# A change to a kernel

A Trainium2 kernel in Tile for eight cores. Each change is traced through the code before it is run; then its result is given, and at the end why.

## The inputs

From the reference program:

~~~python
kernel_name = 'mk_seq_postln_d1_jaxref_r8_3d908b'
~~~

The reference program's inputs, by name, type and shape, before any split over the cores:

~~~text
L0_attn_x: bfloat16 [4, 1024, 128]
L0_attn_ln_w: bfloat16 [128]
L0_attn_ln_b: bfloat16 [128]
L0_attn_W_in: bfloat16 [128, 512]
L0_attn_conv_w: bfloat16 [256, 1, 4]
L0_attn_conv_b: bfloat16 [256]
L0_attn_W_xproj: bfloat16 [256, 136]
L0_attn_W_dt: bfloat16 [8, 256]
L0_attn_b_dt: bfloat16 [256]
L0_attn_A_log: bfloat16 [256, 64]
L0_attn_D: bfloat16 [256]
L0_attn_W_out: bfloat16 [256, 128]
L0_ffn_router_w: bfloat16 [4, 128, 4]
L0_ffn_router_b: bfloat16 [4, 4]
L0_ffn_ln_g: bfloat16 [4, 4, 128]
L0_ffn_ln_b: bfloat16 [4, 4, 128]
L0_ffn_w1: bfloat16 [4, 4, 128, 512]
L0_ffn_b1: bfloat16 [4, 4, 512]
L0_ffn_w2: bfloat16 [4, 4, 512, 128]
L0_ffn_b2: bfloat16 [4, 4, 128]
~~~

## The kernel

This version passes the check below. Lines that stand in the diff are not repeated here, as marked.

~~~python
from contextlib import ExitStack
import concourse.bass as bass
import concourse.tile as tile
from concourse import mybir
from concourse.replica_groups import get_cc_xor_peer_info
DT = mybir.dt
F32, BF = DT.float32, DT.bfloat16
ALU = mybir.AluOpType
AF = mybir.ActivationFunctionType
AX = mybir.AxisListType
PSUM = bass.MemoryType.PSUM
T = 1024
NW = 34
TP = 1056
EPS = 1e-5
P8 = ("core_a", "core_b")
L0 = "L0_attn_"
LF = "L0_ffn_"
def input_shard_spec():
    return {
        L0 + "x": (P8, None, None),
        L0 + "W_dt": (None, "hbm"),
        L0 + "b_dt": ("hbm",),
        L0 + "A_log": ("hbm", None),
        L0 + "D": ("hbm",),
        L0 + "W_out": ("hbm", None),
    }
def _bc(ap, dim, n):
    a = [list(d) for d in ap.ap]
    a.insert(dim, [0, n])
# ... lines 31 to 47 stand in the diff
    i = {k[len(L0):] if k.startswith(L0) else k[len(LF):]: v for k, v in ins.items() if k.startswith(L0)}
    f = {k[len(LF):]: v for k, v in ins.items() if k.startswith(LF)}
    V, S, G, PE, SY = nc.vector, nc.scalar, nc.gpsimd, nc.tensor, nc.sync
    with ExitStack() as es:
        cst = es.enter_context(tc.tile_pool(name="cst", bufs=1))
        big = es.enter_context(tc.tile_pool(name="big", bufs=1))
        wk = es.enter_context(tc.tile_pool(name="wk", bufs=2))
        pid = nc.partition_id()
        h = pid % 2
        man = ExitStack()
        man.enter_context(tc.manual_schedule(engines={mybir.EngineType.PE, mybir.EngineType.Activation,
                                                      mybir.EngineType.DVE, mybir.EngineType.Pool}))
        x_sb = big.tile([128, 8, 128], BF, name="x_sb")
        xv = i["x"][0].rearrange("(t p) m -> p t m", p=128)
        wxi = big.tile([128, 2, 128], BF, name="wxi")
        wz = big.tile([128, 128], BF, name="wz")
        cw = big.tile([128, 2, 512], BF, name="cw")
        wx = big.tile([128, 2, 136], BF, name="wx")
        wdt = cst.tile([8, 128], BF, name="wdt")
        pp = cst.tile([128, 6], BF, name="pp")
        wout = big.tile([128, 128], BF, name="wout")
        alog = big.tile([128, 64], BF, name="alog")
        Win = i["W_in"]
        cwf = i["conv_w"].rearrange("d o k -> o (d k)")
        def col(eng, k, src):
            eng.dma_start(out=pp[:, k : k + 1], in_=src.rearrange("(d o) -> d o", o=1))
        offs = [h * 128, (1 - h) * 128]
        NL = "natural_log_exp_and_others"
        S.preload_act_table_set(NL)
        SY.dma_start(out=x_sb[:, 0:2], in_=xv[:, 0:2])
        SY.dma_start(out=cw[:, 0, :], in_=cwf[:, bass.ds(offs[0] * 4, 512)].broadcast_to([128, 512]))
        SY.dma_start(out=wxi[:, 0, :], in_=Win[:, bass.ds(offs[0], 128)])
        col(S, 0, i["ln_w"])
        col(S, 1, i["ln_b"])
        SY.dma_start(out=cw[:, 1, :], in_=cwf[:, bass.ds(offs[1] * 4, 512)].broadcast_to([128, 512]))
        SY.dma_start(out=wxi[:, 1, :], in_=Win[:, bass.ds(offs[1], 128)])
        col(SY, 4, i["conv_b"][bass.ds(offs[0], 128)])
        SY.dma_start(out=alog[:], in_=i["A_log"][:, :])
        col(SY, 5, i["conv_b"][bass.ds(offs[1], 128)])
        SY.dma_start(out=wx[:, 0, :], in_=i["W_xproj"][bass.ds(offs[0], 128), :])
        SY.dma_start(out=wx[:, 1, :], in_=i["W_xproj"][bass.ds(offs[1], 128), :])
        SY.dma_start(out=wdt[:], in_=i["W_dt"][:, :])
        col(SY, 2, i["b_dt"])
        SY.dma_start(out=x_sb[:, 2:8], in_=xv[:, 2:8])
        SY.dma_start(out=wz[:], in_=Win[:, bass.ds(h * 128 + 256, 128)])
        col(SY, 3, i["D"])
        SY.dma_start(out=wout[:], in_=i["W_out"][:, :])
        ones = cst.tile([128, 128], BF, name="ones")
        V.memset(ones[:], 1.0)
# ... lines 97 to 103 stand in the diff
        u = big.tile([128, 2, TP], BF, name="u")
        sz = big.tile([128, T], BF, name="sz")
        dl = big.tile([128, TP], BF, name="dl")
        dtu = big.tile([128, TP], BF, name="dtu")
        Cb = big.tile([128, TP, 2], BF, name="Cb")
        yg1 = big.tile([128, TP], BF, name="yg1")
        xnT = big.tile([128, 3 + T], BF, name="xnT")
        V.memset(xnT[:, 0:3], 0.0)
        V.memset(u[:, :, T:], 0.0)
        V.memset(dl[:, T:], 0.0)
        V.memset(dtu[:, T:], 0.0)
        mj = cst.tile([128, 8], F32, name="mj")
        V.reduce_sum(mj[:], ident[:].rearrange("p (g a) -> p a g", a=8), axis=AX.X)
        mg = cst.tile([128, 8], F32, name="mg")
        V.reduce_sum(mg[:], ident[:].rearrange("p (d g a) -> p g d a", d=2, g=8), axis=AX.XY)
        mdh = cst.tile([128, 2], F32, name="mdh")
        V.reduce_sum(mdh[:], ident[:].rearrange("p (d a) -> p d a", d=2), axis=AX.X)
        i64 = cst.tile([128, 64], F32, name="i64")
        V.reduce_sum(i64[:], ident[:].rearrange("p (d r) -> p r d", d=2), axis=AX.X)
        ei = cst.tile([128, 64], F32, name="ei")
        V.memset(ei[:, 32:33], 0.0)
        V.tensor_copy(ei[:, 0:32], i64[:, 0:32])
        V.tensor_copy(ei[:, 33:64], i64[:, 32:63])
        mwq = cst.tile([128, 4], F32, name="mwq")
        V.reduce_sum(mwq[:], ei[:].rearrange("p (w t) -> p w t", t=16), axis=AX.X)
        mtf = cst.tile([128, 16], F32, name="mtf")
        V.reduce_sum(mtf[:], ei[:].rearrange("p (w t) -> p t w", t=16), axis=AX.X)
        mt = cst.tile([128, 16], BF, name="mt")
        V.tensor_copy(mt[:], mtf[:])
        ms1 = cst.tile([128, 1], F32, name="ms1")
        V.tensor_scalar(ms1[:], i64[:, 0:1], -1.0, 1.0, op0=ALU.mult, op1=ALU.add)
        mB0 = cst.tile([128, 4, 2], BF, name="mB0")
        mB1 = cst.tile([128, 4, 2], BF, name="mB1")
        xo = big.tile([128, 4, 128], BF, name="xo")
        snd = big.tile([128, 4, 128], BF, name="snd")
        rcv = big.tile([128, 4, 128], BF, name="rcv")
        res = big.tile([128, 4, 128], BF, name="res")
        every = big.tile([128, 8, 4, 128], BF, name="every")
        dA = [big.tile([128, 2, 64, 32], F32, name=f"dA{k}") for k in range(2)]
        for k in range(2):
            G.memset(dA[k][:, :, :, 0:1], 0.0)
        G.memset(every[:], 0.0)
        ps = es.enter_context(tc.tile_pool(name="ps", bufs=1, space=PSUM))
# ... lines 147 to 169 stand in the diff
        def conv(cs, q, tag):
            n = cs.stop - cs.start
            pc = ps.tile([128, n], F32, name="pc", tag=tag, bufs=2 if tag == "d" else 1)
            for k in range(4):
                PE.matmul(pc[:], wck[:, q, k, :], xnT[:, cs.start + k : cs.stop + k], start=k == 0, stop=k == 3)
            return S.activation(u[:, q, cs], pc[:], AF.Silu, bias=ppf[:, 4 + q : 5 + q])
        def gatez(cs, tag):
# ... lines 177 to 205 stand in the diff
            pC = ps.tile([128, cs.stop - cs.start], F32, name="pC", tag=tag)
            for q in range(2):
                PE.matmul(pC[:], wcx[:, q, :], u[:, q, cs], start=q == 0, stop=q == 1)
# ... lines 209 to 222 stand in the diff
        Ad = big.tile([128, 2, 64], BF, name="Ad")
        for d in range(2):
            G.tensor_scalar(Ad[:, d, :], nA[:], mdh[:, d : d + 1], -1.0, op0=ALU.mult, op1=ALU.mult)
        for g in range(8):
            G.tensor_scalar(Aw[:, g, :], Ad[:].rearrange("p d n -> p (d n)"), mg[:, g : g + 1], None, op0=ALU.mult)
        conv(c0, 0, "d")
        first_silu = conv(c0, 1, "d")
        S.preload_act_table_set(NL)
        mjb = cst.tile([128, 8, 62], BF, name="mjb")
        V.tensor_copy(mjb[:], _bc(mj[:], 2, 62))
# ... lines 233 to 240 stand in the diff
        lgr = big.tile([32, 128], BF, name="lgr")
        b1r = big.tile([128, 512], BF, name="b1r")
        b2r = big.tile([128, 512], BF, name="b2r")
        rw = big.tile([128, 4, 4], BF, name="rw")
        rwf = big.tile([128, 4, 4], F32, name="rwf")
        rb = big.tile([1, 16], BF, name="rb")
        rbf = big.tile([1, 16], F32, name="rbf")
        onef = big.tile([1, 128], F32, name="onef")
        G.memset(onef[:], 1.0)
        lgf = big.tile([128, 2, 16], F32, name="lgf")
        tri = big.tile([128, 4, 4], F32, name="tri")
        identf = cst.tile([128, 128], F32, name="identf")
        id2 = cst.tile([128, 128], BF, name="id2")
        def bd_rows(cp):
            t0 = 62 * cp
            pb = ps.tile([128, 128], F32, name="pb", tag="m", bufs=1)
            for d in range(2):
                for q in range(2):
                    PE.matmul(pb[d * 64 : d * 64 + 64, 0:64], u[:, q, t0 : t0 + 64], wx[:, q, 8:72], start=q == 0, stop=q == 1)
            for d in range(2):
                PE.matmul(pb[d * 64 : d * 64 + 64, 64:128], dtu[:, t0 : t0 + 64], ident[:, d * 64 : d * 64 + 64], start=True, stop=True)
            bd = wk.tile([128, 128], BF, name="bd")
            S.copy(bd[:], pb[:])
            return bd
        def spread_delta(cp, E):
            t0 = 62 * cp
            dB = wk.tile([128, 8, 62], BF, name="dB")
            E.tensor_tensor(dB[:], _bc(dl[:, t0 + 1 : t0 + 63], 1, 8), mjb[:], ALU.mult)
            return dB
        def spread_bd(cp, bd, E1, E2):
            lB = wk.tile([128, 4, 2, 64], BF, name="lB", bufs=3)
            mB = mB0 if cp == 0 else mB1
# ... lines 273 to 279 stand in the diff
            PE.matmul(pa[:, :, 0:62], Aw[:, g, :], dB[:], start=True, stop=True)
            return S.activation(dA[cp % 2][:, :, g * 8 : g * 8 + 8, 1:32].rearrange("p w j s -> p j w s"),
                         pa[:, :, 0:62].rearrange("p j (w s) -> p j w s", w=2), AF.Exp)
        NC = 17
        dBs, LR = {}, {}
        dBs[0] = spread_delta(0, V)
        bd0 = bd_rows(0)
        LR[0] = spread_bd(0, bd0, V, V)
        dBs[1] = spread_delta(1, V)
        for g in range(4):
            decay(0, g, dBs[0])
        bd1 = bd_rows(1)
        LR[1] = spread_bd(1, bd1, G, G)
# ... lines 293 to 300 stand in the diff
                G.tensor_scalar(Dd[:, d, w, :], i64[:], ppf[:, 3:4], mdh[:, d : d + 1], op0=ALU.mult, op1=ALU.mult)
        late = []
        late.append(SY.dma_start(out=xo[:], in_=i["x"][0].rearrange("(t r p) m -> p t r m", p=128, r=2)[:, :, bass.ds(h, 1), :].rearrange("p t r m -> p t (r m)")))
        G.memset(b1r[:], 0.0)
        G.memset(b2r[:], 0.0)
        late.append(SY.dma_start(out=lgr[0:16], in_=f["ln_g"].rearrange("l e h -> (l e) h")))
        late.append(SY.dma_start(out=lgr[16:32], in_=f["ln_b"].rearrange("l e h -> (l e) h")))
        late.append(SY.dma_start(out=b1r[0:16], in_=f["b1"].rearrange("l e f -> (l e) f")))
        late.append(SY.dma_start(out=b2r[0:4], in_=f["b2"].rearrange("l e h -> l (e h)")))
        late.append(SY.dma_start(out=rw[:], in_=f["router_w"].rearrange("l h e -> h l e")))
        late.append(SY.dma_start(out=rb[:], in_=f["router_b"].rearrange("(o l) e -> o (l e)", o=1)))
        w1t = []
        for le in range(16):
            t = wk.tile([128, 512], BF, name="w1t", bufs=4)
            late.append(SY.dma_start(out=t[:], in_=f["w1"][le // 4, le % 4]))
            w1t.append(t)
            late.append(SY.dma_start(out=w2[:, le], in_=f["w2"][le // 4, le % 4].rearrange("(c f) h -> f c h", c=4)))
        for dm in late:
            tc.add_manual_dep(dm.ins, first_silu.ins.name, mybir.DependencyInfo(mybir.DependencyClass.Sync, mybir.DependencyReason.DATA), reason="late load")
        coll = es.enter_context(tc.collective(replica_groups=[list(range(8))], shared_outs=[rcv[:], every[:]], sems=8))
        def moe_consts():
            G.tensor_scalar(b1r[:], b1r[:], 1.0 / 128, None, op0=ALU.mult)
            G.tensor_copy(rwf[:], rw[:])
            G.tensor_copy(identf[:], ident[:])
            G.tensor_scalar(id2[:], ident[:], 2.0, None, op0=ALU.mult)
            G.memset(tri[:], 0.0)
            for e in range(1, 4):
                G.memset(tri[:, e, 0:e], 1e-30)
            G.tensor_copy(rbf[:], rb[:])
            pg = ps.tile([128, 32], BF, name="pg", tag="m")
            PE.transpose(pg[:], lgr[:], ident[0:32, 0:32])
            S.copy(lgf[:].rearrange("p a b -> p (a b)"), pg[:])
            G.tensor_tensor(lgf[:, 1], lgf[:, 1], lgf[:, 0], ALU.subtract)
            G.tensor_scalar(lgf[:, 1], lgf[:, 1], 1.0 / 128, None, op0=ALU.mult)
        lws = {}
        def moe_lw(le):
            lw = wk.tile([128, 128], BF, name="lw")
            G.tensor_scalar(lw[:], ident[:], lgf[:, 0, le : le + 1], lgf[:, 1, le : le + 1], op0=ALU.mult, op1=ALU.add)
            lws[le] = lw
        def moe_prep(le):
            pw = ps.tile([128, 512], F32, name="pw", tag="m")
            PE.matmul(pw[:], lws[le][:], w1t[le][:], start=True, stop=False)
            PE.matmul(pw[:], _ap(ident[:, le : le + 1], [(0, 128)]), b1r[:], start=False, stop=True)
            S.copy(w1p[:, le], pw[:])
        own = big.tile([128, 4, 128], F32, name="own")
        ygs = {}
        def gate(t, E):
            cs = slice(t * 256, t * 256 + 256)
            yg = wk.tile([128, 2, 128], BF, name="yg")
            E.tensor_tensor(yg[:].rearrange("p r m -> p (r m)"), yg1[:, cs], sz[:, cs], ALU.mult)
            ygs[t] = yg
        def send(t):
            yg = ygs[t]
            pq = ps.tile([128, 2, 128], F32, name="pq", tag="m")
            PE.matmul(pq[:, 0, :], yg[:, bass.ds(1 - h, 1), :].rearrange("p r m -> p (r m)"), wout[:], start=True, stop=True)
            PE.matmul(pq[:, 1, :], yg[:, bass.ds(h, 1), :].rearrange("p r m -> p (r m)"), wout[:], start=True, stop=False)
            PE.matmul(pq[:, 1, :], id2[:], xo[:, t, :], start=False, stop=True)
            S.copy(snd[:, t, :], pq[:, 0, :])
            S.copy(own[:, t, :], pq[:, 1, :])
            for arm in tc.SwitchCoreId([mybir.EngineType.Pool]):
                peer = get_cc_xor_peer_info(arm.logical, 1, node_id_4=arm.node_id_4)
                coll.remote_dma(rcv[:, t, :], snd[:, t, :], remote_sem=coll.sems[t], pid=peer.peer_pid,
                                routing_id=peer.peer_routing_id, dma_engine_mask=peer.peer_dma_mask)
                coll.wait_inc(coll.sems[t], bin(peer.peer_dma_mask).count("1"), acquire=[rcv[:, t, :]])
        x1 = big.tile([128, 4, 128], F32, name="x1")
        s6 = big.tile([128, 4, 6], F32, name="s6")
        m2 = big.tile([128, 4, 2], F32, name="m2")
        rs = big.tile([128, 4], F32, name="rs")
        ra = big.tile([128, 4, 128], F32, name="ra")
        def norm1(t, E):
            E.tensor_tensor(ra[:, t, :], own[:, t, :], rcv[:, t, :], ALU.add)
        def norm2(t):
            V.bn_stats(s6[:, t, :], ra[:, t, :])
            V.bn_aggr(m2[:, t, :], s6[:, t, :])
        def norm3(t, E):
            S.activation(rs[:, t : t + 1], m2[:, t, 1:2], AF.Ln, bias=epst[:, 0:1])
            S.activation(rs[:, t : t + 1], rs[:, t : t + 1], AF.Exp, scale=-0.5)
            E.tensor_scalar(x1[:, t, :], ra[:, t, :], m2[:, t, 0:1], rs[:, t : t + 1], op0=ALU.subtract, op1=ALU.mult)
        units = [(cp, w, jh) for cp in range(NC) for w in range(2 if cp < NC - 1 else 1) for jh in range(2)]
        hts, pus = {}, {}
        def drive(k):
            cp, w, jh = units[k]
            lB, rD = LR[cp]
            first = cp == 0 and w == 0
            pu = ps.tile([128, 32, 32], F32, name="pu", tag=f"u{jh}", bufs=1)
            for b in range(2):
                j0 = jh * 32 + b * 16
                for q in range(2):
                    PE.matmul(pu[:, b * 16 : b * 16 + 16, q * 16 : q * 16 + 16],
                              lB[:, w * 2 + q].rearrange("p d n -> p (d n)"), rD[:, j0 : j0 + 16, :],
                              start=q == 0, stop=q == 1 and first)
            if not first:
                for b in range(2):
                    j0 = jh * 32 + b * 16
                    src = hts[cp][:, 0, j0 : j0 + 16, 31] if w else hts[cp - 1][:, 1, j0 : j0 + 16, 31]
                    PE.matmul(pu[:, b * 16 : b * 16 + 16, 0], ident[:], src, start=False, stop=True)
            pus[k] = pu
        def scan(k):
            cp, w, jh = units[k]
            V.tensor_tensor_scan(hts[cp][:, w, jh * 32 : jh * 32 + 32, :].rearrange("p j s -> p (j s)"),
                                 dA[cp % 2][:, w, jh * 32 : jh * 32 + 32, :].rearrange("p j s -> p (j s)"),
                                 pus[k][:].rearrange("p j s -> p (j s)"), 0.0, ALU.mult, ALU.add)
        ENDS = (3, 4, 8, 12, 15, 16)
        pys = {"p": None, "p0": 0}
        def contract(cp, s0, s1):
            nw = 2 if cp < NC - 1 else 1
            t0 = 62 * cp
            ht = hts[cp]
            if pys["p"] is None:
                pys["p"] = ps.tile([128, 4, 32, 2, 2], F32, name="py", tag="y", bufs=1)
                pys["p0"] = cp
                npair = min(e for e in ENDS if e >= cp) - cp + 1
                for w in range(nw):
                    for d in range(2):
                        PE.matmul(pys["p"][0 : 64 * nw, 0:npair, :, w, d], Dd[:, d, 0:nw, :].rearrange("p w j -> p (w j)"),
                                  _ap(u[:, 0, 62 * cp + 31 * w :], [(62, npair), (1, 32)]), start=w == 0 and d == 0, stop=False)
            py = pys["p"]
            for s in range(s0, s1):
                PE.matmul(py[0 : 64 * nw, cp - pys["p0"], s, 0:nw], _ap(ht[:, 0, 0, s:], [(32, 64 * nw)]),
                          _ap(Cb[:, t0 + s :, :], [(62, nw), (1, 2)]), start=False, stop=s == 31 and cp in ENDS)
        def evict(cp):
            nw = 2 if cp < NC - 1 else 1
            py, p0 = pys["p"], pys["p0"]
            npair = cp - p0 + 1
            tb = 62 * p0
            for w in range(nw):
                for d in range(2):
                    S.copy(_ap(yg1[d * 64 : d * 64 + 64, tb + 31 * w :], [(62, npair), (1, 32)]),
# ... lines 429 to 454 stand in the diff
            slot = k % 4
            if slot == 0 and cp + 1 < NC:
                hts[cp + 1] = wk.tile([128, 2, 64, 32], BF, name="ht", bufs=3)
            if k + 1 < len(units):
                drive(k + 1)
            scan(k)
            if cp == 0:
# ... lines 462 to 476 stand in the diff
                n = 8 if cp < NC - 1 else 16
                contract(cp - 1, slot * n, slot * n + n)
                if slot == 1 and cp + 2 < NC:
                    bd = bd_rows(cp + 2)
                    dBs[cp + 2] = spread_delta(cp + 2, G)
                    LR[cp + 2] = spread_bd(cp + 2, bd, G, G)
                if slot == 2 and cp == 1:
                    moe_consts()
                    moe_lw(0)
                elif slot % 2 == 0 and 2 <= cp and preps < 16:
                    moe_prep(preps)
# ... lines 488 to 494 stand in the diff
                t = {4: 0, 8: 1, 12: 2}.get(cp - 1)
                if t is not None:
                    todo.setdefault(k + 1, []).append(lambda t=t: gate(t, G))
                    todo.setdefault(k + 2, []).append(lambda t=t: send(t))
# ... lines 499 to 625 stand in the diff
~~~

## The check

Each version is built for the chip and then run in the instruction-level simulator with its race detector on. The run must end, and the outputs must be finite and agree with the reference within bounds. A version can fail by a data race, a semaphore race, a deadlock, NaN or inf, wrong values, a read of memory that it has not written, or a refusal by the build. The simulator fills memory that was never written with NaN and refuses most reads of bytes that still belong to an earlier tile. Tile gives a tile its slot at its first write; tiles of one tag take their slots in the order in which the code first writes them, while other ready work may be reordered; a deadlock over slots is found when the kernel is built.

## Change 1, to the kernel above

~~~diff
--- before.py
+++ after.py
@@ -31,17 +31,6 @@
     return bass.AP(ap.tensor, ap.offset, a)
 def _ap(ap, dims):
     return bass.AP(ap.tensor, ap.offset, [list(ap.ap[0])] + [list(d) for d in dims])
-def newton(V, pool, dst, var, n):
-    a = pool.tile([128, n], F32, name="nw_a")
-    b = pool.tile([128, n], F32, name="nw_b")
-    y = pool.tile([128, n], F32, name="nw_y")
-    V.tensor_scalar(a[:], var, EPS, None, op0=ALU.add)
-    V.tensor_single_scalar(b[:].bitcast(DT.int32), a[:].bitcast(DT.int32), 1, op=ALU.arith_shift_right)
-    V.tensor_scalar(y[:].bitcast(DT.int32), b[:].bitcast(DT.int32), -1.0, float(0x5F3759DF), op0=ALU.mult, op1=ALU.add)
-    for k in range(3):
-        V.tensor_tensor(b[:], y[:], y[:], ALU.mult)
-        V.scalar_tensor_tensor(b[:], b[:], -0.5, a[:], op0=ALU.mult, op1=ALU.mult)
-        V.scalar_tensor_tensor(dst[:] if k == 2 else y[:], b[:], 1.5, y[:], op0=ALU.add, op1=ALU.mult)
 def kernel(tc, ins, outs):
     nc = tc.nc
     out = outs[0]
@@ -97,7 +86,7 @@
         ident = cst.tile([128, 128], BF, name="ident")
         G.affine_select(out=ident[:], in_=ones[:], pattern=[[-1, 128]], base=0, channel_multiplier=1,
                         compare_op=ALU.is_equal, fill=0.0)
-        ec = cst.tile([128, 2], F32, name="ec")
+        ec = cst.tile([128, 6], F32, name="ec")
         V.memset(ec[:], -0.5)
         epst = cst.tile([128, 1], F32, name="epst")
         V.memset(epst[:], EPS)
@@ -147,23 +136,25 @@
         st = big.tile([128, 8, 6], F32, name="st")
         mv = big.tile([128, 8, 2], F32, name="mv")
         rstd = big.tile([128, 8], F32, name="rstd")
-        def ln_stats(t0, t1, act):
+        def ln_stats(t0, t1):
             for t in range(t0, t1):
                 V.bn_stats(st[:, t, :], x_sb[:, t, :])
             for t in range(t0, t1):
                 V.bn_aggr(mv[:, t, :], st[:, t, :])
-            if not act:
-                newton(V, wk, rstd[:, t0:t1], mv[:, t0:t1, 1], t1 - t0)
-                return
-            S.activation(rstd[:, t0:t1], mv[:, t0:t1, 1], AF.Ln, bias=epst[:, 0:1])
-            S.activation(rstd[:, t0:t1], rstd[:, t0:t1], AF.Exp, scale=-0.5)
-        def ln_apply(t0, t1, tag):
+        def ln_hat(t0, t1, E):
+            xh = big.tile([128, t1 - t0, 128], BF, name=f"xh{t0}")
+            for t in range(t0, t1):
+                E.tensor_scalar(xh[:, t - t0, :], x_sb[:, t, :], mv[:, t, 0:1], rstd[:, t : t + 1], op0=ALU.subtract, op1=ALU.mult)
+            return xh
+        def ln_turn(t0, t1, xh, tag, act):
             pt = ps.tile([128, 128 * (t1 - t0)], BF, name="pt", tag=tag)
-            for t in range(t0, t1):
-                xh = wk.tile([128, 128], BF, name="xh", bufs=4)
-                V.tensor_scalar(xh[:], x_sb[:, t, :], mv[:, t, 0:1], rstd[:, t : t + 1], op0=ALU.subtract, op1=ALU.mult)
-                PE.transpose(pt[:, (t - t0) * 128 : (t - t0) * 128 + 128], xh[:], ident[:])
-            V.tensor_scalar(xnT[:, 3 + t0 * 128 : 3 + t1 * 128], pt[:], ppf[:, 0:1], ppf[:, 1:2], op0=ALU.mult, op1=ALU.add)
+            for t in range(t1 - t0):
+                PE.transpose(pt[:, t * 128 : t * 128 + 128], xh[:, t, :], ident[:])
+            dst = xnT[:, 3 + t0 * 128 : 3 + t1 * 128]
+            if act:
+                S.activation(dst, pt[:], AF.Identity, bias=ppf[:, 1:2], scale=ppf[:, 0:1])
+            else:
+                V.tensor_scalar(dst, pt[:], ppf[:, 0:1], ppf[:, 1:2], op0=ALU.mult, op1=ALU.add)
         wck = big.tile([128, 2, 4, 128], BF, name="wck")
         def fold(eng, q):
             eng.tensor_tensor(wck[:, q], _bc(wxi[:, q, :], 1, 4), cw[:, q, :].rearrange("p (d k) -> p k d", k=4), ALU.mult)
@@ -177,29 +168,28 @@
             pz = ps.tile([128, cs.stop - cs.start], F32, name="pz", tag=tag, bufs=2 if tag == "d" else 1)
             PE.matmul(pz[:], wz[:], xnT[:, 3 + cs.start : 3 + cs.stop], start=True, stop=True)
             S.activation(sz[:, cs], pz[:], AF.Silu)
-        def delta(cs, E, tags, between=None):
+        drs = {}
+        def delta_low(cs, E):
             n = cs.stop - cs.start
-            pr = ps.tile([8, n], F32, name="pr", tag=tags[0])
+            pr = ps.tile([8, n], F32, name="pr", tag="m")
             for q in range(2):
                 PE.matmul(pr[:], wx[:, q, 0:8], u[:, q, cs], start=q == 0, stop=q == 1)
-            dr = wk.tile([8, n], BF, name="dr")
-            if E is V:
-                V.tensor_copy(dr[:], pr[:])
-            else:
-                S.copy(dr[:], pr[:])
-            pd = ps.tile([128, n], F32, name="pd", tag=tags[1])
-            PE.matmul(pd[:], wdt[:], dr[:], start=True, stop=True)
-            if between:
-                between()
+            dr = wk.tile([8, n], BF, name=f"dr{cs.start}", bufs=1)
+            (V.tensor_copy if E is V else S.copy)(dr[:], pr[:])
+            drs[cs.start] = dr
+        def delta_soft(cs, E, tag):
+            n = cs.stop - cs.start
+            pd = ps.tile([128, n], F32, name="pd", tag=tag)
+            PE.matmul(pd[:], wdt[:], drs[cs.start][:], start=True, stop=True)
             xx = wk.tile([128, n], F32, name="xx")
             ab = wk.tile([128, n], F32, name="ab")
             S.activation(ab[:], pd[:], AF.Abs, bias=ppf[:, 2:3])
-            if E is V:
-                V.tensor_scalar(xx[:], pd[:], ppf[:, 2:3], 0.0, op0=ALU.add, op1=ALU.max)
-            else:
+            if E is not V:
                 S.activation(xx[:], pd[:], AF.Relu, bias=ppf[:, 2:3])
             S.activation(ab[:], ab[:], AF.Exp, scale=-1.0)
             S.activation(ab[:], ab[:], AF.Ln, bias=1.0)
+            if E is V:
+                V.tensor_scalar(xx[:], pd[:], ppf[:, 2:3], 0.0, op0=ALU.add, op1=ALU.max)
             E.tensor_tensor(dl[:, cs], xx[:], ab[:], ALU.add)
             E.tensor_tensor(dtu[:, cs], dl[:, cs], u[:, 0, cs], ALU.mult)
         def cproj(cs, tag):
@@ -209,14 +199,17 @@
             for d in range(2):
                 S.copy(Cb[d * 64 : d * 64 + 64, cs, d], pC[d * 64 : d * 64 + 64, :])
         c0 = slice(0, 256)
-        ln_stats(0, 2, True)
+        ln_stats(0, 2)
+        S.activation(rstd[:, 0:2], mv[:, 0:2, 1], AF.Ln, bias=epst[:, 0:1])
+        S.activation(rstd[:, 0:2], rstd[:, 0:2], AF.Exp, scale=-0.5)
         nA = big.tile([128, 64], F32, name="nA")
         S.activation(nA[:], alog[:], AF.Exp)
         S.preload_act_table(AF.Silu)
         fold(V, 0)
         ppf = cst.tile([128, 6], F32, name="ppf")
         V.tensor_copy(ppf[:, 0:2], pp[:, 0:2])
-        ln_apply(0, 2, "u0")
+        xh0 = ln_hat(0, 2, V)
+        ln_turn(0, 2, xh0, "u0", False)
         fold(V, 1)
         V.tensor_copy(ppf[:, 4:6], pp[:, 4:6])
         Aw = big.tile([128, 8, 128], BF, name="Aw")
@@ -233,8 +226,15 @@
         V.tensor_tensor(mB0[:], _bc(mwq[:], 2, 2), _bc(mdh[:], 1, 4), ALU.mult)
         V.tensor_copy(ppf[:, 2:3], pp[:, 2:3])
         V.tensor_scalar(mB1[:], mB0[:], ms1[:], None, op0=ALU.mult)
-        delta(c0, V, ("m", "u0"), lambda: ln_stats(2, 8, False))
+        delta_low(c0, V)
+        ln_stats(2, 8)
+        G.tensor_scalar(rstd[:, 2:8], mv[:, 2:8, 1], EPS, None, op0=ALU.add)
+        G.tensor_tensor(rstd[:, 2:8], rstd[:, 2:8], ec[:], ALU.pow)
+        delta_soft(c0, V, "u0")
+        xh1 = ln_hat(2, 8, G)
         wcx = big.tile([128, 2, 128], BF, name="wcx")
+        for q in range(2):
+            G.tensor_copy(wcx[:, q].rearrange("p (d n) -> p d n", d=2), _bc(wx[:, q, 72:136], 1, 2))
         Dd = cst.tile([128, 2, 2, 64], BF, name="Dd")
         w1p = big.tile([128, 16, 512], BF, name="w1p")
         w2 = big.tile([128, 16, 4, 128], BF, name="w2")
@@ -273,7 +273,8 @@
             E1.tensor_tensor(lB[:].rearrange("p a b n -> p (a b) n"), _bc(bd[:, 0:64], 1, 8),
                              _bc(mB[:].rearrange("p a b -> p (a b)"), 2, 64), ALU.mult)
             rD = wk.tile([128, 64, 16], BF, name="rD", bufs=3)
-            E2.tensor_tensor(rD[:], _bc(bd[:, 64:128], 2, 16), _bc(mt[:], 1, 64), ALU.mult)
+            for a, b in ((0, 32), (32, 64)) if E2 is V else ((0, 64),):
+                E2.tensor_tensor(rD[:, a:b], _bc(bd[:, 64 + a : 64 + b], 2, 16), _bc(mt[:], 1, b - a), ALU.mult)
             return lB, rD
         def decay(cp, g, dB):
             pa = ps.tile([128, 8, 64], F32, name="pa", tag="d", bufs=2)
@@ -293,8 +294,6 @@
         G.memset(rcv[:], 0.0)
         G.memset(Cb[0:64, :, 1:2], 0.0)
         G.memset(Cb[64:128, :, 0:1], 0.0)
-        for q in range(2):
-            G.tensor_copy(wcx[:, q].rearrange("p (d n) -> p d n", d=2), _bc(wx[:, q, 72:136], 1, 2))
         G.tensor_copy(ppf[:, 3:4], pp[:, 3:4])
         for d in range(2):
             for w in range(2):
@@ -429,26 +428,145 @@
                            py[w * 64 : w * 64 + 64, 0:npair, :, w, d])
             pys["p"] = None
         c1, c2 = slice(256, 512), slice(512, 1024)
-        def rest(part):
-            if part == 0:
+        def rest(step):
+            if step == 1:
+                ln_turn(2, 8, xh1, "y", True)
+                cproj(c0, "y")
+            elif step == 2:
                 S.preload_act_table(AF.Silu)
-                for c in (c1, c2):
-                    for q in range(2):
-                        conv(c, q, "d")
-            elif part == 1:
+                for q in range(2):
+                    conv(c1, q, "d")
+                conv(c2, 0, "d")
+            elif step == 3:
+                conv(c2, 1, "d")
                 gatez(slice(0, 512), "d")
                 gatez(slice(512, 1024), "d")
                 S.preload_act_table_set(NL)
-                delta(c1, G, ("m", "y"))
-                delta(c2, G, ("m", "y"))
-            else:
-                for c in (slice(0, 512), c2):
-                    cproj(c, "y")
+            elif step == 4:
+                delta_low(c1, G)
+            elif step == 5:
+                delta_soft(c1, G, "m")
+            elif step == 6:
+                cproj(c1, "m")
+            elif step == 8:
+                delta_low(c2, G)
+            elif step == 10:
+                delta_soft(c2, G, "m")
+            elif step == 11:
+                cproj(c2, "m")
+        ms = es.enter_context(tc.tile_pool(name="ms", bufs=2))
+        o = out.rearrange("b (t r p) m -> p t r b m", r=2, p=128)
+        xs = [x1[:, t, :] for t in range(4)]
+        st8, xT8, hh8, cm8 = {}, {}, {}, {}
+        def rsqrt(m):
+            r = ms.tile([128, 1], F32, name="r", bufs=6)
+            G.tensor_scalar(r[:], m[:, 1:2], EPS, None, op0=ALU.add)
+            G.tensor_tensor(r[:], r[:], ec[:, 0:1], ALU.pow)
+            return r
+        def stats(src):
+            sb = ms.tile([128, 6], F32, name="sb", bufs=6)
+            m = ms.tile([128, 2], F32, name="mm", bufs=6)
+            V.bn_stats(sb[:], src)
+            V.bn_aggr(m[:], sb[:])
+            return m, rsqrt(m)
+        def norm(dst, src, mr, E):
+            E.tensor_scalar(dst, src, mr[0][:, 0:1], mr[1][:], op0=ALU.subtract, op1=ALU.mult)
+        def moe_in(k):
+            l, t = divmod(k, 4)
+            x = xs[t]
+            pf = ps.tile([128, 128], F32, name="pf", tag="m")
+            PE.transpose(pf[:], x, identf[:])
+            xf = ms.tile([128, 128], F32, name="xf")
+            S.copy(xf[:], pf[:])
+            xh = ms.tile([128, 128], BF, name="xhm")
+            norm(xh[:], x, st8[t], V)
+            pt = ps.tile([128, 128], BF, name="ptm", tag="m" if k < 2 else "y")
+            PE.transpose(pt[:], xh[:], ident[:])
+            xT = ms.tile([128, 128], BF, name="xT")
+            V.tensor_scalar(xT[:], pt[:], 1.0, None, op0=ALU.add)
+            xT8[k] = xT
+            pl = ps.tile([128, 4], F32, name="pl", tag="m")
+            PE.matmul(pl[:], xf[:], rwf[:, l, :], start=True, stop=False)
+            PE.matmul(pl[:], onef[:], rbf[:, l * 4 : l * 4 + 4], start=False, stop=True)
+            lo = ms.tile([128, 4], F32, name="lo")
+            V.tensor_copy(lo[:], pl[:])
+            gt = ms.tile([128, 4, 4], F32, name="gt")
+            V.tensor_tensor(gt[:], _bc(lo[:], 2, 4), _bc(lo[:], 1, 4), ALU.subtract)
+            V.tensor_tensor(gt[:], gt[:], tri[:], ALU.is_lt)
+            rk = ms.tile([128, 4], F32, name="rk")
+            V.reduce_sum(rk[:], gt[:], axis=AX.X)
+            q0 = ms.tile([128, 4], F32, name="q0")
+            q1 = ms.tile([128, 4], F32, name="q1")
+            df = ms.tile([128, 4], F32, name="df")
+            th = ms.tile([128, 2], F32, name="th")
+            cm = ms.tile([128, 4], F32, name="cm", bufs=3)
+            G.tensor_scalar(q0[:], rk[:], 0.0, 0.5, op0=ALU.is_equal, op1=ALU.mult)
+            G.tensor_scalar(q1[:], rk[:], 1.0, 0.5, op0=ALU.is_equal, op1=ALU.mult)
+            G.tensor_tensor(df[:], q0[:], q1[:], ALU.subtract)
+            G.tensor_tensor(q0[:], q0[:], q1[:], ALU.add)
+            G.tensor_tensor(lo[:], lo[:], df[:], ALU.mult)
+            cm8[k] = (lo, df, q0, th, cm)
+        def moe_weights(k):
+            lo, df, q0, th, cm = cm8[k]
+            V.reduce_sum(th[:, 0:1], lo[:], axis=AX.X)
+            S.activation(th[:, 1:2], th[:, 0:1], AF.Tanh)
+            V.scalar_tensor_tensor(cm[:], df[:], th[:, 1:2], q0[:], op0=ALU.mult, op1=ALU.add)
+        def moe_up(k, part, early):
+            l = k // 4
+            if part == 0:
+                hh8[k] = ms.tile([128, 16, 128], BF, name="hh", bufs=3)
+            for a in range(part * 8, part * 8 + 8, 4 if early else 8):
+                n = 4 if early else 8
+                ph = ps.tile([128, n, 128], F32, name="ph", tag="d" if early else f"u{part}", bufs=2 if early else 1)
+                for c in range(n):
+                    fc = a + c
+                    PE.matmul(ph[:, c, :], w1p[:, l * 4 + fc // 4, (fc % 4) * 128 : (fc % 4) * 128 + 128], xT8[k][:], start=True, stop=True)
+                S.activation(hh8[k][:, a : a + n, :], ph[:], AF.Gelu)
+        def moe_down(k):
+            l, t = divmod(k, 4)
+            hh, cm = hh8.pop(k), cm8.pop(k)[4]
+            py2 = ps.tile([128, 512], F32, name="py2", tag="d", bufs=2)
+            PE.matmul(py2[:], _ap(ident[:, l : l + 1], [(0, 128)]), b2r[:], start=True, stop=False)
+            for e in range(4):
+                for c in range(4):
+                    PE.matmul(py2[:, e * 128 : e * 128 + 128], hh[:, e * 4 + c, :], w2[:, l * 4 + e, c, :],
+                              start=False, stop=e == 3 and c == 3)
+            xn = ms.tile([128, 128], F32, name="xn", bufs=8)
+            for e in range(4):
+                V.scalar_tensor_tensor(xn[:], py2[:, e * 128 : e * 128 + 128], cm[:, e : e + 1],
+                                       xs[t] if e == 0 else xn[:], op0=ALU.mult, op1=ALU.add)
+            xs[t] = xn[:]
+            if l < 3:
+                st8[t] = stats(xs[t])
+        fins = {}
+        def final_sum(t):
+            fin = ms.tile([128, 128], F32, name="fin", bufs=4)
+            V.tensor_tensor(fin[:], xs[t], x1[:, t, :], ALU.add)
+            fins[t] = (fin, stats(fin[:]))
+        def final_send(t):
+            fin, mr = fins[t]
+            norm(res[:, t, :], fin[:], mr, V)
+            for arm in tc.SwitchCoreId([mybir.EngineType.Pool]):
+                rank = arm.logical % 8
+                if rank:
+                    peer = get_cc_xor_peer_info(arm.logical, rank, node_id_4=arm.node_id_4)
+                    coll.remote_dma(every[:, rank, t, :], res[:, t, :], remote_sem=coll.sems[4 + t], pid=peer.peer_pid,
+                                    routing_id=peer.peer_routing_id, dma_engine_mask=peer.peer_dma_mask)
+                else:
+                    inc = sum(bin(get_cc_xor_peer_info(arm.logical ^ k, k, node_id_4=arm.node_id_4).peer_dma_mask).count("1") for k in range(1, 8))
+                    coll.wait_inc(coll.sems[4 + t], inc, acquire=[every[:, :, t, :]])
+            SY.dma_start(out=o[:, t, 0, 0, :], in_=res[:, t, :])
+            ev = every[:].rearrange("p (b r) t m -> p b r t m", r=2)
+            SY.dma_start(out=o[:, t, 1, :, :], in_=ev[:, :, 1, t, :])
+            SY.dma_start(out=o[:, t, 0, 1:, :], in_=ev[:, 1:, 0, t, :])
+        tail = {
+            61: [lambda: st8.__setitem__(0, stats(x1[:, 0, :])), lambda: st8.__setitem__(1, stats(x1[:, 1, :]))],
+            64: [lambda: st8.__setitem__(2, stats(x1[:, 2, :])), lambda: moe_in(0), lambda: moe_weights(0), lambda: moe_up(0, 0, True), lambda: moe_up(0, 1, True)],
+        }
         hts[0] = wk.tile([128, 2, 64, 32], BF, name="ht", bufs=3)
         drive(0)
         for g in range(4, 8):
             decay(0, g, dBs[0])
-        ln_apply(2, 8, "y")
         todo = {}
         preps = 0
         for k, (cp, w, jh) in enumerate(units):
@@ -462,15 +580,11 @@
                 if slot < 2:
                     for g in range(slot * 4, slot * 4 + 4):
                         decay(1, g, dBs[1])
-                else:
-                    rest(slot - 2)
                 if slot == 1:
                     bd = bd_rows(2)
                     dBs[2] = spread_delta(2, G)
                     LR[2] = spread_bd(2, bd, G, G)
             else:
-                if cp == 1 and slot == 0:
-                    rest(2)
                 if cp + 1 < NC:
                     for g in (slot * 2, slot * 2 + 1):
                         last_exp = decay(cp + 1, g, dBs[cp + 1])
@@ -488,7 +602,12 @@
                     preps += 1
                     if preps < 16:
                         moe_lw(preps)
+            rest(k)
             for fn in todo.pop(k, []):
+                fn()
+            if k == 63:
+                S.preload_act_table(AF.Gelu)
+            for fn in tail.get(k, []):
                 fn()
             if cp >= 1 and k % 4 == (3 if cp < NC - 1 else 1) and cp - 1 in ENDS:
                 evict(cp - 1)
@@ -499,127 +618,38 @@
                     todo.setdefault(k + 4, []).append(lambda t=t: norm1(t, G))
                     todo.setdefault(k + 7, []).append(lambda t=t: norm2(t))
                     todo.setdefault(k + 8, []).append(lambda t=t: norm3(t, G))
-        for k in sorted(todo):
-            for fn in todo[k]:
-                fn()
+        moe_in(1)
+        moe_weights(1)
+        moe_up(1, 0, True)
         contract(NC - 1, 0, 32)
         evict(NC - 1)
         gate(3, V)
         send(3)
+        moe_up(1, 1, True)
+        moe_in(2)
+        moe_weights(2)
+        for k in range(2, 17):
+            l, t = divmod(k, 4)
+            if k == 2:
+                norm1(3, V)
+                norm2(3)
+                r3 = rsqrt(m2[:, 3, :])
+                V.tensor_scalar(x1[:, 3, :], ra[:, 3, :], m2[:, 3, 0:1], r3[:], op0=ALU.subtract, op1=ALU.mult)
+                moe_down(0)
+                st8[3] = stats(x1[:, 3, :])
+            if k < 16:
+                moe_up(k, 0, False)
+            if 2 < k < 15 or k == 2:
+                moe_in(k + 1)
+            if k < 16:
+                moe_up(k, 1, False)
+            if 2 <= k < 15:
+                moe_weights(k + 1)
+            if k > 2 or k == 2:
+                moe_down(k - 1)
+            if k >= 13:
+                final_sum(k - 13)
+            if k >= 14:
+                final_send(k - 14)
+        final_send(3)
         man.close()
-        ms = es.enter_context(tc.tile_pool(name="ms", bufs=2))
-        o = out.rearrange("b (t r p) m -> p t r b m", r=2, p=128)
-        def rsqrt(n, m):
-            r = ms.tile([128, n], F32, name=f"r{n}", bufs=4)
-            G.tensor_scalar(r[:], m[:, :, 1], EPS, None, op0=ALU.add)
-            G.tensor_tensor(r[:], r[:], ec[:, 0:n], ALU.pow)
-            return r
-        def stats(src):
-            n = src.shape[1]
-            s = ms.tile([128, n, 6], F32, name=f"s{n}", bufs=4)
-            m = ms.tile([128, n, 2], F32, name=f"m{n}", bufs=4)
-            for t in range(n):
-                V.bn_stats(s[:, t, :], src[:, t, :])
-            for t in range(n):
-                V.bn_aggr(m[:, t, :], s[:, t, :])
-            return m, rsqrt(n, m)
-        def norm(dst, src, m, r):
-            for t in range(src.shape[1]):
-                V.tensor_scalar(dst[:, t, :], src[:, t, :], m[:, t, 0:1], r[:, t : t + 1], op0=ALU.subtract, op1=ALU.mult)
-        def route(l, x):
-            n = x.shape[1]
-            pf = ps.tile([128, n * 128], F32, name="pf", tag="m")
-            for t in range(n):
-                PE.transpose(pf[:, t * 128 : t * 128 + 128], x[:, t, :], identf[:])
-            xf = ms.tile([128, n * 128], F32, name=f"xf{n}")
-            S.copy(xf[:], pf[:])
-            pl = ps.tile([128, n, 4], F32, name="pl", tag="m")
-            for t in range(n):
-                PE.matmul(pl[:, t, :], xf[:, t * 128 : t * 128 + 128], rwf[:, l, :], start=True, stop=False)
-                PE.matmul(pl[:, t, :], onef[:], rbf[:, l * 4 : l * 4 + 4], start=False, stop=True)
-            lo = ms.tile([128, n, 4], F32, name=f"lo{n}")
-            V.tensor_copy(lo[:], pl[:])
-            gt = ms.tile([128, n, 4, 4], F32, name=f"gt{n}")
-            V.tensor_tensor(gt[:], _bc(lo[:], 3, 4), _bc(lo[:], 2, 4), ALU.subtract)
-            V.tensor_tensor(gt[:], gt[:], _bc(tri[:], 1, n), ALU.is_lt)
-            rk = ms.tile([128, n, 4], F32, name=f"rk{n}")
-            V.reduce_sum(rk[:], gt[:], axis=AX.X)
-            q0 = ms.tile([128, n, 4], F32, name=f"q0{n}")
-            q1 = ms.tile([128, n, 4], F32, name=f"q1{n}")
-            df = ms.tile([128, n, 4], F32, name=f"df{n}")
-            G.tensor_scalar(q0[:], rk[:], 0.0, 0.5, op0=ALU.is_equal, op1=ALU.mult)
-            G.tensor_scalar(q1[:], rk[:], 1.0, 0.5, op0=ALU.is_equal, op1=ALU.mult)
-            G.tensor_tensor(df[:], q0[:], q1[:], ALU.subtract)
-            G.tensor_tensor(q0[:], q0[:], q1[:], ALU.add)
-            G.tensor_tensor(lo[:], lo[:], df[:], ALU.mult)
-            th = ms.tile([128, n], F32, name=f"th{n}")
-            cm = ms.tile([128, n, 4], F32, name=f"cm{n}")
-            V.reduce_sum(th[:], lo[:], axis=AX.X)
-            S.activation(th[:], th[:], AF.Tanh)
-            G.tensor_tensor(df[:], df[:], _bc(th[:], 2, 4), ALU.mult)
-            G.tensor_tensor(cm[:], df[:], q0[:], ALU.add)
-            return cm
-        def layer(l, x, first=None):
-            n = x.shape[1]
-            m, r = stats(x)
-            xh = ms.tile([128, n, 128], BF, name=f"xhm{n}")
-            norm(xh, x, m, r)
-            pt = ps.tile([128, n * 128], BF, name="ptm", tag="y")
-            for t in range(n):
-                PE.transpose(pt[:, t * 128 : t * 128 + 128], xh[:, t, :], ident[:])
-            xT = ms.tile([128, n * 128], BF, name=f"xT{n}")
-            V.tensor_scalar(xT[:], pt[:], 1.0, None, op0=ALU.add)
-            N = n * 128
-            hh = ms.tile([128, 16, N], BF, name=f"hh{n}", bufs=2)
-            per = 1024 // N
-            for k in range(16 // per):
-                ph = ps.tile([128, per, N], F32, name="ph", tag=f"u{k % 2}")
-                for c in range(per):
-                    fc = k * per + c
-                    PE.matmul(ph[:, c, :], w1p[:, l * 4 + fc // 4, (fc % 4) * 128 : (fc % 4) * 128 + 128], xT[:], start=True, stop=True)
-                a = S.activation(hh[:, k * per : k * per + per, :], ph[:], AF.Gelu)
-                if first is not None:
-                    tc.add_manual_dep(a.ins, first.ins.name, mybir.DependencyInfo(mybir.DependencyClass.NoSync, mybir.DependencyReason.DATA), reason="table order")
-            cm = route(l, x)
-            xn = ms.tile([128, n, 128], F32, name=f"xn{n}", bufs=4)
-            for t in range(n):
-                py2 = ps.tile([128, 512], F32, name="py2", tag="d", bufs=2)
-                PE.matmul(py2[:], _ap(ident[:, l : l + 1], [(0, 128)]), b2r[:], start=True, stop=False)
-                for e in range(4):
-                    for c in range(4):
-                        PE.matmul(py2[:, e * 128 : e * 128 + 128], hh[:, e * 4 + c, t * 128 : t * 128 + 128],
-                                  w2[:, l * 4 + e, c, :], start=False, stop=e == 3 and c == 3)
-                for e in range(4):
-                    V.scalar_tensor_tensor(xn[:, t, :], py2[:, e * 128 : e * 128 + 128], cm[:, t, e : e + 1],
-                                           x[:, t, :] if e == 0 else xn[:, t, :], op0=ALU.mult, op1=ALU.add)
-            return xn
-        GROUPS = [(0, 2), (2, 4)]
-        norm1(3, V)
-        norm2(3)
-        r3 = rsqrt(1, m2[:, 3:4, :])
-        V.tensor_scalar(x1[:, 3, :], ra[:, 3, :], m2[:, 3, 0:1], r3[:], op0=ALU.subtract, op1=ALU.mult)
-        xs = [x1[:, a:b, :] for a, b in GROUPS]
-        for l in range(4):
-            for g in range(len(GROUPS)):
-                xs[g] = layer(l, xs[g], last_exp if l == 0 else None)
-        for g, (a, b) in enumerate(GROUPS):
-            gs = slice(a, b)
-            n = b - a
-            fin = ms.tile([128, n, 128], F32, name="fin")
-            V.tensor_tensor(fin[:], xs[g][:], x1[:, gs, :], ALU.add)
-            m, r = stats(fin)
-            norm(res[:, gs, :], fin, m, r)
-            for arm in tc.SwitchCoreId([mybir.EngineType.Pool]):
-                rank = arm.logical % 8
-                if rank:
-                    peer = get_cc_xor_peer_info(arm.logical, rank, node_id_4=arm.node_id_4)
-                    coll.remote_dma(every[:, rank, gs, :], res[:, gs, :], remote_sem=coll.sems[4 + g], pid=peer.peer_pid,
-                                    routing_id=peer.peer_routing_id, dma_engine_mask=peer.peer_dma_mask)
-                else:
-                    inc = sum(bin(get_cc_xor_peer_info(arm.logical ^ k, k, node_id_4=arm.node_id_4).peer_dma_mask).count("1") for k in range(1, 8))
-                    coll.wait_inc(coll.sems[4 + g], inc, acquire=[every[:, :, gs, :]])
-            SY.dma_start(out=o[:, gs, 0, 0, :], in_=res[:, gs, :])
-            ev = every[:].rearrange("p (b r) t m -> p b r t m", r=2)
-            for t in range(a, b):
-                SY.dma_start(out=o[:, t, 1, :, :], in_=ev[:, :, 1, t, :])
-                S.dma_start(out=o[:, t, 0, 1:, :], in_=ev[:, 1:, 0, t, :])
~~~

### Trace

1. Hunks in order.
- `newton` is deleted; `ec` grows to [128, 6].
- `ln_apply` splits into `ln_hat` (`xh0`, `xh1` in `big`) and `ln_turn` (PSUM, V or ACT evacuation). `ln_stats` loses its `act` branch.
- `delta` splits into `delta_low` (tag "m", `drs`) and `delta_soft`.
- `c0` set-up: Ln/Exp for `rstd[:, 0:2]`, G `pow` for `rstd[:, 2:8]`; the `wcx` copy moves earlier.
- `spread_bd` writes `rD` in two halves when `E2 is V`.
- `rest` becomes steps 1 to 11 keyed by `k`.
- The tail MoE is rewritten per 128-token tile; pool `ms` opens earlier; `final_send` uses `sems[4 + t]`; `man.close()` moves to the end.

2. PSUM space. `pu` is 32·32·4 = 4096 B, two banks, for each of u0 and u1; "d" is two banks, "m" one, "y" 4·32·2·2·4 = 2048 B, one. Total 8. New tiles: early `ph` 4·128·4 = 2048 B in "d"; late `ph` 4096 B in u0/u1; `pt` in "y" 768·2 = 1536 B; `py2` 2048 B in "d". No tag grows.

3. LN part. Who writes `rstd[:, 2:8]`? `G.tensor_scalar(rstd[:, 2:8], mv[:, 2:8, 1], EPS, ...)`, after `ln_stats(2, 8)`, then `pow` with `ec[:]`, [128, 6] against [128, 6]. Everything on Pool is SBUF, so the PSUM ban in the Trainium skill's PSUM page is kept. `ln_hat(2, 8, G)` reads `x_sb`, `mv`, `rstd`, also SBUF. `ln_turn(..., True)` puts Identity on ACT with per-partition scale and bias from `ppf[:, 0:2]`, written before. ACT may read bf16 PSUM; its output is SBUF. Each transpose has 128 columns, an even unit-step run, so no half-word is lost.

4. Is everything ready for the first trips of `rest`?
- k=1: `ln_turn(2, 8)` fills `xnT` from 259 up; `cproj(c0)` reads `wcx`, now copied before. Both use "y", and the first `contract(0, ...)` opens "y" at k=4.
- k=2, 3: `conv(c1)`, `conv(c2)` and the gates under Silu; NL returns at the end of k=3. The cp=0 decays run only for `slot < 2`, so no Exp falls between.
- `bd_rows(3)` at k=5 reads columns 186..249, inside c0. `bd_rows(4)` with `spread_delta(4)` at k=9 reads 248..311, needing `dl` and `dtu` of c1, written at k=5. `bd_rows(8)` at k=25 reads 496..559; c2 comes at k=10.
- `contract(4)` starts at k=20 and reads `Cb` 248..309; c1 is projected at k=6. `contract(8)` at k=36 follows c2 at k=11. `contract(16)` ends at 992+31 = 1023.
No read precedes its writer.

5. Can "y" or "m" be wanted while held? From k=4 "y" is held until each `evict`. The new steps from 4 on all use "m", each tile being written and drained before the next first write in code order. `moe_in(0)` and `moe_in(1)` take "m" for `ptm` because `k < 2`; `moe_in(2)` takes "y" after `evict(NC - 1)`. Since the four engines follow code order, and each earlier tile's last read comes before the next tile's first write, no slot cycle appears.

6. `drs`: with bufs=1, `dr0` is read in `delta_soft(c0)` before `delta_low(c1)`; `dr256` at k=5 before `dr512` at k=8. Even a shared slot would be free. `xh0` is likewise finished before `xh1`.

7. `rD` halves: `rD[:, 0:32]` and `[:, 32:64]`, operands `bd[:, 64:96]` and `bd[:, 96:128]`, broadcast to [128, 32, 16]; `mt` becomes [128, 32, 16]. Full cover, same values.

8. End of scan. The dropped drain `for k in sorted(todo)`: is anything left? For t=2, cp=13, the evict is at k=55, and `norm3` falls at 63; the last unit is 65. Nothing remains. At k=63 `norm3(2)` runs in `todo` before the Gelu preload, and the last decay was in the body. `x1[:, 2, :]` is therefore written before `stats` at k=64. `w1p`: two preps per cp from cp=2 complete at cp=9.

9. MoE rotation.
- `hh`, bufs=3: before k=2, hh0 and hh1 exist; `moe_down(0)` precedes `moe_up(2, 0, False)`. At k=8: hh7 is live, hh8 is new, hh6 was drained at k=7. Last: hh15 drained at k=16.
- `xT`, bufs=2: `moe_in(k+1)` sits between the two halves of up k, so exactly two are live.
- `cm`, bufs=3: `moe_weights(k+1)` writes while cm of k-1 and k are live; cm of k-2 was read in the previous trip. At k=2, cm0 is consumed by `moe_down(0)` first.
- `xn`, bufs=8: tile k reuses k-8, last read in down k-4.
- `r`, bufs=6: allocation for down k reuses that of down k-6, whose last norm was in `moe_in(k-2)`, done in trip k-3. The first six are s0, s1, s2, r3, down0, s3; the seventh reuses s0, already read.
- Layer order: `moe_in(4)` in trip 3 needs down 0, done in trip 2; `moe_in(15)` in trip 14 needs down 11, done in trip 12.

10. Values. `_bc(lo[:], 2, 4)` and `_bc(lo[:], 1, 4)` give [128, 4, 4], matching `tri`. `lo` is overwritten by G only after `gt` has used it. `cm = df*th + q0` is the former pair of G operations. In `ph`, each matmul is a whole group with `start=True`; clearing the bank's bits keeps earlier data, as the Trainium skill's PSUM page says. In `py2` one start covers all 512 columns, then accumulation.

11. Final exchange. `final_sum(t)` at k=13+t follows `moe_down(12+t)` in the same trip; `final_send(0..2)` at k=14..16, and 3 afterwards. Semaphores 4..7 lie within `sems=8`, disjoint from 0..3 of `send`, one wait each. Could core 0's Pool wait form a cycle? Rank 0 only waits and the other ranks only send; their Pool streams need nothing from core 0's later work, since the pair exchange 0..3 is finished. `acquire=[every[:, :, t, :]]` covers all `ev` reads of that t; the remote writes of another t are disjoint. The local output DMA reads `res[:, t, :]`, never rewritten.

12. Space. `big` gains 512 + 1536 B; `wk` loses `xh` and the newton tiles; `hh` falls from 16 KiB to 12 KiB. Growth is not at issue.

13. Weighing. No fault was met. The riskiest access is `bd_rows(4)` with `spread_delta(4)` at k=9, reading c1 columns now produced piecemeal; it is closed by `elif step == 5: delta_soft(c1, G, "m")`. The remaining doubt is how the builder treats the core-switched sends and waits now inside the manual schedule, although `send` already has that form there. The forecast is a pass.

Verdict before the run: it passes the check (chance of passing: 83 in 100).

### Result

The version passed the check.

## Why change 1 passed

A near version deadlocked:

~~~text
concourse.bass_interp.DeadlockException: Deadlock detected!
Tile ptm_5462 (needed by I-5463, InstMatmult from kernel.py::484) is waiting for a slot of tag 'y' of pool 'ps' (bufs=1); all of that tag's slots are held by py_4188.
If the tiles on a line above must be live at the same time, raise bufs= for their tag or give some of them another tag.
Core 0, ins I-5465, InstTensorScalarPtr from kernel.py::486 deadlocked waiting for instruction I-5463, InstMatmult from kernel.py::484 to complete in instruction I-5465
Core 0, ins I-5467, InstMatmult from kernel.py::489 deadlocked waiting for instruction I-5463, InstMatmult from kernel.py::484 to start in instruction I-5467
[cut]
~~~

From that version to this one:

~~~diff
--- before.py
+++ after.py
@@ -481,5 +481,5 @@
             xh = ms.tile([128, 128], BF, name="xhm")
             norm(xh[:], x, st8[t], V)
-            pt = ps.tile([128, 128], BF, name="ptm", tag="y")
+            pt = ps.tile([128, 128], BF, name="ptm", tag="m" if k < 2 else "y")
             PE.transpose(pt[:], xh[:], ident[:])
             xT = ms.tile([128, 128], BF, name="xT")
~~~

The easiest place to break is `moe_in(0)`, run from `tail` at k=64 under manual schedule. There cp=16, slot 0, so `contract(cp - 1, slot * n, slot * n + n)` has issued steps 0 to 15 of pair 15. Steps 16 to 31 come at k=65, and only then does `evict(cp - 1)` drain `py`. Tag "y" has one slot, so `py` still holds it at k=64.

The line that keeps this right is `tag="m" if k < 2 else "y"`. In "m", `pf` is drained by `S.copy(xf[:], pf[:])` before `ptm`, and `ptm` by the `xT` operation before `pl`.

The near version had `tag="y"` always. Its message says `ptm_5462`, needed by I-5463, waits for the slot held by `py_4188`. By the hunk's line numbers, line 484 is the `PE.transpose(pt[:], xh[:], ident[:])` of `moe_in`, and only the call `moe_in(0)` is made while `py` is open. So I-5463 stands on PE before the matmuls that finish `py`, and the slot could never be freed. I-5465 and I-5467 wait behind I-5463.

The deciding rule, from the message and the code: with bufs=1 and engines held to code order, a first write may not precede, on its own engine, work that the release of the slot's holder needs; here the evict on ACT needs the last matmuls on PE. By code order `moe_in(1)` follows the k=65 evict and precedes `contract(NC - 1, 0, 32)`, so "y" looks free there (not run).

The trace in hindsight. The forecast was right. Step 5 decided it: it names the hold on "y" until each `evict` and the `k < 2` choice, though without the trips k=64 and k=65, and step 13 ranked another access as riskiest.

Step 4, "reads `Cb` 248..309": the last column is 248 + 31 + 31 = 310, still inside c1. Step 11, "core 0's Pool wait": `coll.wait_inc` by default executes nothing on Pool; it declares a count, and later accesses to the `acquire` buffers wait. The absence of a cycle stands. Step 9, "reuses that of down k-6": by its own list of the first six, this holds only from k=6. Down 5 takes the `r` slot of s3, and down 6 that of down 0; both were last read in trips 2 and 3, so the conclusion stands.

Step 13's doubt about core-switched sends inside the manual schedule is settled for the check by the pass, not for a chip.

To carry over. When a new tile borrows a one-slot PSUM tag inside a manually ordered loop, find the exact trip of its first write and check that the holder's last matmul and its evacuation come earlier in code order.
